# A change to a kernel

A Trainium2 kernel in raw Bass. Each change is traced through the code before it is run; then its result is given, and at the end why.

## The inputs

From the reference program:

~~~python
kernel_name = 'mk_perceiver_d2_seqx_r2_e4c3b0'
~~~

The reference program's inputs, by name, type and shape:

~~~text
x: float32 [1, 512, 512]
ctx_1024: float32 [1, 8192, 512]
mask_BxS2_bk0: bool [1, 8192]
mask_Bx1xSxS2_ik1: int32 [1, 1, 512, 8192]
L0_xattn_Wq: float32 [512, 512]
L0_xattn_bq: float32 [512]
L0_xattn_Wkv: float32 [1024, 512]
L0_xattn_bkv: float32 [1024]
L0_xattn_qn_w: float32 [32]
L0_xattn_qn_b: float32 [32]
L0_xattn_kn_w: float32 [32]
L0_xattn_kn_b: float32 [32]
L0_xattn_Wo: float32 [512, 512]
L0_xattn_bo: float32 [512]
L0_attn_w_qkv: float32 [512, 1536]
L0_attn_b_qkv: float32 [1536]
L0_attn_w_out: float32 [512, 512]
L0_attn_b_out: float32 [512]
L0_ffn_router: float32 [512, 8]
L0_ffn_W1: float32 [8, 512, 2048]
L0_ffn_W2: float32 [8, 2048, 512]
L1_xattn_Wq: float32 [512, 512]
L1_xattn_bq: float32 [512]
L1_xattn_Wk: float32 [512, 512]
L1_xattn_bk: float32 [512]
L1_xattn_Wv: float32 [512, 512]
L1_xattn_bv: float32 [512]
L1_xattn_Wo: float32 [512, 512]
L1_xattn_bo: float32 [512]
L1_attn_cantor_coords: float32 [1024]
L1_attn_Wq: float32 [512, 512]
L1_attn_Wk: float32 [512, 512]
L1_attn_Wv: float32 [512, 512]
L1_attn_Wo: float32 [512, 512]
L1_attn_bo: float32 [512]
L1_ffn_Wg: float32 [512, 8]
L1_ffn_W1: float32 [8, 512, 1024]
L1_ffn_W2: float32 [8, 1024, 512]
~~~

## The kernel

This version passes the check below. Parts that the changes do not touch are left out, as marked.

~~~python
from contextlib import ExitStack
import numpy as np
import concourse.bass as bass
from concourse import mybir
F32 = mybir.dt.float32
BF16 = mybir.dt.bfloat16
I32 = mybir.dt.int32
U8 = mybir.dt.uint8
ALU = mybir.AluOpType
ACT = mybir.ActivationFunctionType
AX = mybir.AxisListType
P = 128
D = 512
T = 512
NQ = T // P
DC = D // P
H = 16
HD = D // H
G = P // HD
S2 = 8192
KB = 512
NB = S2 // KB
KT_ = KB // P
E = 8
NR = 15
# ... lines 26 to 33 left out
C_N0, C_L0, C_N1, C_L1, C_NR, C_E, C_M = 0, 1, 32, 33, 64, 65, 81
def consts():
    p = np.arange(P)
# ... lines 37 to 42 stand in the diff
         "index": np.tile(p[:, None], (1, P)) * 1.0,
         "head_cols": (p[:, None] // HD == p[None, :] % G) / HD,
         "head_rows": (p[:, None] % HD == p[None, :] // HD) * 1.0,
         "pick": np.tile(pick[:, None], (1, P)), "rows": rows}
    return np.concatenate([c[k] for k in CONST], axis=1).astype(np.float32)
# ... lines 48 to 63 left out
    for _ in range(3):
        parts.append(a.astype(bf))
        a = a - parts[-1].astype(np.float32)
    return np.stack(parts, axis=-3)
class Attention:
    def __init__(self, name, wq, wk, wv, wo, bo, fixed=None, count=None, norm=False, row_mask=False):
        self.name, self.wq, self.wk, self.wv, self.wo, self.bo = name, wq, wk, wv, wo, bo
        self.fixed = fixed
# ... lines 72 to 89 left out
def wait_alone(eng, sem, value):
    eng.wait_ge(sem, value)
    eng.sem_inc(UNWAITED[0], 1)
def raised(nc, m, loops):
    fresh, m.fresh = m.fresh, []
    if not loops:
        return 0
    for j, sem in enumerate(fresh):
        (nc.gpsimd, nc.sync, nc.vector)[j % 3].sem_inc(sem, 1)
    nc.all_engine_barrier()
    return 1
# ... lines 101 to 118 left out
def active_blocks(nc, m, tag, flags, count, unmasked=None):
    steps_done, products_done, loaded = m.sem(tag + "_dve"), m.sem(tag + "_pe"), m.sem(tag + "_loaded")
    F, POS, LST, RF = m.small[0:NB, 80:81], m.small[0:NB, 82:83], m.small[0:NB, 84:84 + NB], m.small[:, 116:120]
    with nc.Block() as block:
        @block.sync
        def _(sp):
            if unmasked is None:
                sp.dma_start(m.CON[:, :, :], m.d["consts"].rearrange("p (k n) -> p k n", n=P)).then_inc(loaded, 16)
                sp.dma_start(m.KMW[0:NB, :], m.d["keymask"]).then_inc(loaded, 16)
                sp.wait_ge(loaded, 32)
                for t, src in ((m.VT[:, :, :], m.d["vectors"].rearrange("p (v c) -> p v c", c=4)),
                               (m.X[:, :, :], m.d["x"].rearrange("(t p) d -> p t d", p=P))):
                    sp.dma_start(t, src).then_inc(loaded, 16)
                sp.wait_ge(loaded, 64)
        @block.vector
        def _(dve):
# ... lines 135 to 168 left out
        def _(pe):
            t = nc.tensor
            k = 7
            if unmasked is not None:
# ... lines 173 to 176 left out
                for q in range(NQ):
                    t.matmul(m.bank[0][0:NB, 1 + q:2 + q], m.ones[:, 0:NB], RF[:, q:q + 1], start=False, stop=True,
                             skip_group_check=True)
# ... lines 180 to 190 left out
def normalise(nc, m, tag, L=None):
    steps_done, std_ready, transposed, copied = m.sem(tag + "_ln"), m.sem(tag + "_ln_sqrt"), m.sem(tag + "_ln_tr"), m.sem(tag + "_ln_xnt")
# ... lines 193 to 195 left out
    with nc.Block() as block:
        @block.sync
        def _(sp):
            if L is not None:
                for t, src, sem in ((m.WQ, L.wq, m.wq_loaded), (m.WK, L.wk, m.wkv_loaded), (m.WV, L.wv, m.wkv_loaded)):
                    sp.dma_start(t[:, :, :], m.d[src].rearrange("(c p) n -> p c n", p=P)).then_inc(sem, 16)
        @block.vector
        def _(dve):
            v = nc.vector
            for t in range(NQ):
                v.bn_stats(ST[:, 6 * t:6 * t + 6], m.X[:, t, :]).then_inc(steps_done, 1)
            dve.wait_ge(steps_done, 4)
            for t in range(NQ):
                v.bn_aggr(MV[:, 2 * t:2 * t + 2], ST[:, 6 * t:6 * t + 6]).then_inc(steps_done, 1)
            dve.wait_ge(steps_done, 8)
            v.tensor_scalar(SD, MV.rearrange("p (t k) -> p t k", k=2)[:, :, 1], 1e-5, None, ALU.add).then_inc(steps_done, 1)
            dve.wait_ge(std_ready, 1)
            v.reciprocal(SD, SD).then_inc(steps_done, 1)
            dve.wait_ge(steps_done, 10)
            for t in range(NQ):
                v.tensor_scalar(m.XN[:, t, :], m.X[:, t, :], MV[:, 2 * t:2 * t + 1], SD[:, t:t + 1],
                                ALU.subtract, ALU.mult).then_inc(steps_done, 1)
            for c in (0, 2):
                dve.wait_ge(transposed, c + 1)
                v.tensor_copy(m.XNT[:, c, :], m.bank[c][:, :]).then_inc(copied, 1)
        @block.scalar
        def _(act):
            act.wait_ge(steps_done, 9)
            nc.scalar.activation(SD, SD, ACT.Sqrt).then_inc(std_ready, 1)
            for c in (1, 3):
                act.wait_ge(transposed, c + 1)
                nc.scalar.activation(m.XNT[:, c, :], m.bank[c][:, :], ACT.Copy).then_inc(copied, 1)
            act.wait_ge(copied, DC)
        @block.tensor
        def _(pe):
            pe.wait_ge(steps_done, 14)
            for c in range(DC):
                for t in range(NQ):
                    last = nc.tensor.transpose(m.bank[c][:, t * P:(t + 1) * P], m.XN[:, t, c * P:(c + 1) * P], m.ident[:, :])
                last.then_inc(transposed, 1)
# ... lines 236 to 245 left out
def rows(g, n=HD):
    return slice(HD * g, HD * g + n)
def queries(nc, m, L):
    n = L.name
    steps_done, projected = m.sem(n + "_q_dve"), m.sem(n + "_q_pe")
# ... lines 251 to 331 left out
def row_maxima(nc, m, L):
    Q = queries(nc, m, L)
    m.fresh = []
# ... lines 335 to 363 left out
    B = raised(nc, m, dyn)
# ... lines 365 to 370 left out
    def load_context(eng, j, kbs):
        at = slice(L.count + 1 + j, L.count + 2 + j) if isinstance(j, int) else bass.ds(j + (L.count + 1), 1)
        b = eng.value_load(m.CTL[0:1, at], min_val=0, max_val=NB - 1)
        for kb in kbs:
            eng.dma_start(m.CT[:, :, kb * P:(kb + 1) * P],
                          m.d["ctx"][bass.ds(b, 1), :, :, kb * P:(kb + 1) * P].rearrange("a p c k -> (a p) c k")).then_inc(context_loaded[kb], 16)
    with nc.Block() as block:
        @block.sync
        def _(sp):
            nb = blocks_to_do(sp, m, L)
            def load_mask(j):
                b = sp.value_load(m.CTL[0:1, (bass.ds(j + (L.count + 1), 1) if not isinstance(j, int) else slice(j + L.count + 1, j + L.count + 2))],
                                  min_val=0, max_val=NB - 1)
                if L.row_mask:
                    sp.dma_start(m.MI[:, :, :], m.d["mask_q"][bass.ds(b, 1)].rearrange("a p t k -> (a p) t k")).then_inc(mask_loaded, 16)
                else:
                    sp.dma_start(m.KMW[:, :], m.d["keymask"][bass.ds(b, 1)].to_broadcast([P, KB // 4])).then_inc(mask_loaded, 16)
            def keep_keys(j, c):
                wait_alone(sp, keys_final, j * DC + c + 1 + B)
                sp.dma_start(m.KSAVE[one(j), :, c, :].rearrange("a p n -> (a p) n"), m.KF[:, c, :]).then_inc(keys_stored[c], 16)
            def keep_values(j, kb):
                wait_alone(sp, bank_read, j * NPROD + V_PROD + kb + 1 + B)
                sp.dma_start(m.VSAVE[one(j), :, kb, :].rearrange("a p n -> (a p) n"), m.V[:, kb, :]).then_inc(values_stored[kb], 16)
            if dyn:
                load_context(sp, 0, range(KT_))
                load_mask(0)
            else:
# ... lines 398 to 403 stand in the diff
                    keep_values(j, kb)
                for c in range(DC):
                    keep_keys(j, c)
            keep(0)
            def load_counted(i):
                with sp.If(i < NB // 4):
                    i4 = first_iterations(nc, i)
                    wait_alone(sp, counted, i * 4 * NQ + B)
                    for u in range(4):
                        sp.dma_start(m.COUNT[u], m.d["mask_q"][bass.ds(i4 * 4 + u, 1)].rearrange("a p t k -> (a p) t k")).then_inc(count_loaded[u], 16)
# ... lines 414 to 428 left out
        def _(pe):
# ... lines 430 to 525 left out
        def _(act):
# ... lines 527 to 689 left out
def shifts(nc, m, L):
    n = L.name
    steps_done, transposed, cleared, shifts_written = (m.sem(n + x) for x in ("_shift_dve", "_shift_tr", "_shift_zero", "_shift_copied"))
    m.wo_loaded = m.sem(n + "_wo")
    R, PART = m.small[:, 0:64], m.MXB
# ... lines 695 to 748 left out
    inverted, normalised, output_ready, x_added, chunk_ready = (m.sem(n + x) for x in ("_inv", "_norm", "_proj", "_x", "_biased"))
# ... lines 750 to 790 left out
def weighted_values(nc, m, L):
    M, O = shifts(nc, m, L), project_out(nc, m, L)
    m.fresh = []
    n = L.name + "_pv"
    mask_loaded, scores_ready, exp_ready, product_done, sum_taken = (m.sem(n + x) for x in ("_mask", "_scores", "_exp", "_product", "_psum"))
    added_up, bias_ready, sum_zeroed = (m.sem(n + x) for x in ("_acc", "_bias", "_zeroed"))
    keys_loaded = [m.sem(f"{n}_keys{c}") for c in range(DC)]
    steps = [(c, k) for c in range(DC) for k in range(KT_)]
# ... lines 799 to 803 left out
    B = raised(nc, m, dyn)
    with nc.Block() as block:
        @block.sync
        def _(sp):
            nb = blocks_to_do(sp, m, L)
            def load_mask(j):
                b = sp.value_load(m.CTL[0:1, (bass.ds(j + (L.count + 1), 1) if not isinstance(j, int) else slice(j + L.count + 1, j + L.count + 2))],
                                  min_val=0, max_val=NB - 1)
# ... lines 812 to 837 left out
        def _(pe):
            nb = blocks_to_do(pe, m, L)
            t = nc.tensor
            def times_values(i, s):
# ... lines 842 to 846 left out
                for g in range(G):
                    h = G * c + g
                    last = t.matmul(m.bank[6 + c % 2][rows(g), q0:q1], m.V[:, kt[k], HD * h:HD * h + HD],
                                    m.PE_[:, s % NP, g, q0:q1], start=k == 0, stop=k == KT_ - 1,
                                    skip_group_check=not dyn)
# ... lines 852 to 917 left out
        def _(pool):
            M.gpsimd(pool)
            O.gpsimd(pool)
        @block.scalar
        def _(act):
            nb = blocks_to_do(act, m, L)
            a = nc.scalar
            def exponentials(i, s):
                c, k = steps[s]
                q0, q1 = L.queries_of[kt[k]]
                act.wait_ge(product_done, i * NS + max(0, s - NP + 1) + B)
                act.wait_ge(sum_taken, i * NS + max(0, s - NP + 1) + B)
                for half in range(2):
                    act.wait_ge(scores_ready, (i * NS + s) * 2 + half + 1 + B)
                    a.activation(m.PE_[:, s % NP, 2 * half:2 * half + 2, q0:q1], m.pair[(2 * s + half) % 3][:, :, q0:q1],
                                 ACT.Exp).then_inc(exp_ready, 1)
            def body(i):
                for s in range(NS):
                    exponentials(i, s)
            M.scalar(act)
            over_blocks(act, L, nb, body)
            O.scalar(act)
        @block.vector
        def _(dve):
            nb = blocks_to_do(dve, m, L)
            v = nc.vector
            def bias(i, kb):
                dve.wait_ge(mask_loaded, i * 16 + 16 + B)
                if L.row_mask:
                    v.scalar_tensor_tensor(m.MBK[:, kb, :], m.MI[:, kb, :], 1.0, m.RNROW[:, :],
                                           ALU.is_equal, ALU.mult).then_inc(bias_ready, 1)
                else:
                    ks = slice(kb * P, (kb + 1) * P)
                    v.tensor_scalar(m.KEYROW[:, ks], m.KM[:, ks], m.rows[:, 0:1], m.rows[:, 1:2],
                                    ALU.mult, ALU.add).then_inc(bias_ready, 1)
            def body(i):
                def add_up(c):
                    dve.wait_ge(product_done, i * NS + KT_ * c + KT_ + B)
                    if dyn:
                        dve.wait_ge(added_up, i * DC + c + B)
                        v.tensor_tensor(m.OACC[:, c, :], m.OACC[:, c, :], m.bank[6 + c % 2], ALU.add).then_inc(added_up, 1)
                    else:
                        v.tensor_copy(m.OACC[:, c, :], m.bank[6 + c % 2]).then_inc(added_up, 1)
                for s, (c, k) in enumerate(steps):
# ... lines 962 to 965 left out
                    dve.wait_ge(exp_ready, (i * NS + s) * 2 + 2 + B)
# ... lines 967 to 970 left out
                    else:
                        v.tensor_tensor(dst, dst, m.PE_[:, s % NP, :, q0:q1], ALU.add).then_inc(sum_taken, 1)
# ... lines 973 to 982 left out
            over_blocks(dve, L, nb, body)
            O.vector(dve)
def attention(nc, m, L):
# ... lines 986 to 994 stand in the diff
    T1, T2 = s[:, 96:128], s[:, 128:160]
    MM = [s[:, 160:164], s[:, 164:168]]
    IX, AA, BB = s[:, 168:172], s[:, 172:176], s[:, 176:180]
    SM = s[:, 180:212]
    NE, RD, CU = s[0:E, 212:213], s[0:E, 213:214], s[0:E, 214:215]
    LE = s[0:E, 216:232]
    RK = s[:, 232:264]
    def r3(x):
        return x.rearrange("p (t e) -> p t e", e=E)
# ... lines 1004 to 1023 stand in the diff
            m.steps = 0
            def do(ins):
                m.steps += 1
                ins.then_inc(steps_done, 1)
                dve.wait_ge(steps_done, m.steps)
            dve.wait_ge(products_done, 1)
            do(v.tensor_copy(LG, m.bank[0][:, 0:32]))
            if probs:
# ... lines 1032 to 1034 left out
                dve.wait_ge(exp_ready, 1)
# ... lines 1036 to 1039 left out
            for k in range(2):
# ... lines 1041 to 1044 left out
                do(v.tensor_reduce(IX, r3(T2), AX.X, ALU.min))
                do(v.tensor_tensor(r3(ONE[k]), ramp8, bc(IX), ALU.is_equal))
                if k == 0:
# ... lines 1048 to 1054 stand in the diff
                do(v.reciprocal(BB, AA))
# ... lines 1056 to 1088 stand in the diff
            pe.wait_ge(router_loaded, 16)
            for q in range(NQ):
                for d in range(DC):
                    last = t.matmul(m.bank[0][:, E * q:E * q + E], m.XNT[:, d, q * P:(q + 1) * P], m.WR[:, d, :],
                                    start=d == 0, stop=d == DC - 1)
# ... lines 1094 to 1104 stand in the diff
            t.matmul(m.bank[4][:, 0:E], RD.to_broadcast([E, P]), m.before[0:E, 0:E], start=True, stop=True)
# ... lines 1106 to 1245 stand in the diff
                    for k in range(NF):
# ... lines 1247 to 1277 stand in the diff
        m.d = d
        m.mark = {}
        def sb(name, shape, dt=F32):
            return ctx.enter_context(nc.sbuf_tensor(name, shape, dt))
        m.open_sems, m.fresh = [], []
        def sem(name):
            m.open_sems.append(nc.alloc_semaphore(name=name))
            m.fresh.append(m.open_sems[-1])
            return m.open_sems[-1]
# ... lines 1287 to 1290 left out
        m.sem = sem
        m.X, m.XN, m.XNT = sb("X", [P, NQ, D]), sb("XN", [P, NQ, D]), sb("XNT", [P, DC, T])
        m.BIG = sb("BIG", [P, 8 * DC * KB])
        m.KF, m.CT, m.V = sb("KF", [P, DC, KB]), sb("CT", [P, DC, KB]), sb("V", [P, KT_, D])
# ... lines 1295 to 1302 stand in the diff
        m.COUNT = [big(2 + k).bitcast(I32).rearrange("p (q n) -> p q n", q=NQ) for k in range(4)]
        rest = 6 * DC * KB
        m.JUNK = m.BIG[:, rest:rest + 2 * KB].bitcast(BF16).rearrange("p (b n) -> p b n", n=KB)
# ... lines 1306 to 1312 left out
        m.MI, m.MB = m.MASK[:, 0].bitcast(I32), m.MASK[:, 1]
# ... lines 1314 to 1319 left out
        m.CON, m.VT = sb("CON", [P, len(CONST), P]), sb("VT", [P, len(VEC), 4])
        m.IDB, m.ONEB, m.PICK = (sb(x, [P, P], BF16) for x in ("IDB", "ONEB", "PICK"))
        m.KMW, m.KBIAS = sb("KM", [P, KB // 4], I32), sb("KBIAS", [P, KT_])
# ... lines 1323 to 1341 stand in the diff
        attention(nc, m, Attention("L0x", "L0x_wq", "L0x_wk", "L0x_wv", "L0x_wo", 0, count=C_N0, norm=True))
        layer_done()
# ... lines 1344 to 1351 stand in the diff
        layer_done()
# ... lines 1353 to 1360 stand in the diff
            def _(sp):
                sp.dma_start(out.rearrange("(t p) d -> p t d", p=P), m.X[:, :, :]).then_inc(stored, 16)
                sp.wait_ge(stored, 16)
        layer_done()
def laid_out(i):
# ... lines 1366 to 1375 left out
    d["L0x_wq"], d["L0x_wk"], d["L0x_wv"], d["L0x_wo"] = a["L0_xattn_Wq"].T, wkv[:D].T, wkv[D:].T, a["L0_xattn_Wo"].T
    w = a["L0_attn_w_qkv"]
    d["L0a_wq"], d["L0a_wk"], d["L0a_wv"], d["L0a_wo"] = w[:, :D], w[:, D:2 * D], w[:, 2 * D:], a["L0_attn_w_out"]
# ... lines 1379 to 1386 stand in the diff
           "zero": np.zeros(D, np.float32)}
    for x in ("qn_w", "qn_b", "kn_w", "kn_b"):
        vec[x] = np.tile(a[f"L0_xattn_{x}"], D // HD)
# ... lines 1390 to 1406 left out
~~~

## The check

Each version is built for the chip and then run in the instruction-level simulator with its race detector on. The run must end, and the outputs must be finite and agree with the reference within bounds. A version can fail by a data race, a semaphore race, a deadlock, NaN or inf, wrong values, a read of memory that it has not written, or a refusal by the build. The simulator fills memory that was never written with NaN and refuses most reads of bytes that still belong to an earlier tile.

## Change 1, to the kernel above

~~~diff
--- before.py
+++ after.py
@@ -37,6 +37,7 @@
     pick = (p % HD == 3) * 1.0
     rows = np.zeros((P, P))
     rows[:, 0], rows[:, 1] = -NEG * pick, np.where(pick > 0, NEG, 1.0)
+    rows[:, HD:2 * HD] = p[:, None] % HD == p[None, :HD]
     c = {"ident": np.eye(P), "group_mean": (p[:, None] // HD == p[None, :] // HD) / HD,
          "before": (p[:, None] < p[None, :]) * 1.0, "upto": (p[:, None] <= p[None, :]) * 1.0,
          "ones": np.ones((P, P)), "ramp": np.tile(p[None, :], (P, 1)) * 1.0,
@@ -398,6 +399,10 @@
                 sp.dma_start(m.MB[:, :, :], m.d["biases"][L.fixed, 0]).then_inc(mask_loaded, 16)
                 for j in range(BIAS_PARTS[L.fixed]):
                     sp.dma_start(m.MBF[j], m.d["bias_parts"][L.fixed, :, j]).then_inc(m.bias_loaded, 16)
+                if L.fixed == 0:
+                    slots_cleared = m.sem(n + "_slots")
+                    sp.dma_start(m.XS[:, :], m.d["zeros"].to_broadcast(list(m.XS.shape))).then_inc(slots_cleared, 16)
+                    sp.wait_ge(slots_cleared, 16)
                 return
             def keep(j):
                 for kb in range(KT_):
@@ -986,9 +991,19 @@
     normalise(nc, m, L.name, L)
     row_maxima(nc, m, L)
     weighted_values(nc, m, L)
-def route(nc, m, tag, router, probs):
-    parts_ready, rest_ready = m.sem(tag + "_parts12"), m.sem(tag + "_rests")
-    router_loaded, steps_done, products_done, exp_ready = m.sem(tag + "_router"), m.sem(tag + "_rt_dve"), m.sem(tag + "_rt_pe"), m.sem(tag + "_rt_act")
+def mixture(nc, m, tag, router, w1, w2, F, RS, probs, relu2):
+    NF = F // KB
+    XTRA = RS - P
+    steps_done, products_done, exp_ready, router_loaded = (m.sem(tag + x) for x in ("_rt_dve", "_rt_pe", "_rt_act", "_router"))
+    scattered, gathered = m.sem(tag + "_scattered"), [m.sem(f"{tag}_gathered{j}") for j in range(2 * NQ)]
+    m.fresh = []
+    w1_loaded, w2_loaded, hidden_ready, w2_used = ([m.sem(f"{tag}_{x}_{k}") for k in range(NF)] for x in ("w1", "w2", "h", "used"))
+    rows_loaded, transposed, tokens_copied = (m.sem(tag + x) for x in ("_rows", "_tr", "_tokens"))
+    activated, hidden_copied, extra_ready, extra_copied = (m.sem(tag + x) for x in ("_sigmoid", "_act", "_extra", "_extra_in"))
+    extra_summed, output_copied, extra_output_copied = (m.sem(tag + x) for x in ("_folded", "_yout", "_yextra"))
+    output_stored, extra_stored = m.sem(tag + "_ystored"), m.sem(tag + "_xstored")
+    B = raised(nc, m, True)
+    x_added = m.sem(tag + "_xadd")
     s = m.small
     LG = s[:, 0:32]
     ONE = [s[:, 32:64], s[:, 64:96]]
@@ -1004,20 +1019,22 @@
     def bc(x):
         return x.unsqueeze(2).to_broadcast([P, NQ, E])
     ramp8 = m.ramp[:, 0:E].unsqueeze(1).to_broadcast([P, NQ, E])
-    def second_part(act):
-        act.wait_ge(rest_ready, 1)
-        nc.scalar.activation(m.XP[1], m.PS[:, :, :], ACT.Copy).then_inc(parts_ready, 1)
+    GW = m.GW[:, :].rearrange("p (t k) -> p t k", k=2)
+    GS = m.GS[:, :].rearrange("p (t k) -> p t k", k=2)
+    slot = [m.BIG[:, k * DC * KB:(k + 1) * DC * KB].rearrange("p (c n) -> p c n", c=DC) for k in range(8)]
+    W1, W2 = slot[0:NF], slot[NF:2 * NF]
+    ROWS, ROWSX = m.CT[:, 0, :], m.CT[0:XTRA, 1, :]
+    XE = m.KF[:, :, :].rearrange("p c n -> p (c n)")[:, 0:DC * RS].rearrange("p (c n) -> p c n", n=RS)
+    EX = m.V[:, :, :].rearrange("p c n -> p (c n)")[:, 0:8 * RS].rearrange("p (a b n) -> p a b n", a=2, b=2)
+    HS = m.PB[:, :, :, :].rearrange("p a b n -> p (a b n)")[:, 0:4 * NF * RS].rearrange("p (a n) -> p a n", n=RS)
+    Y, YX4, YX = m.PS[:, 0, :], m.PS[:, 1, :], m.PS[0:XTRA, 2, :]
+    GY = m.ACC[:, :, :, :].rearrange("p a c n -> p (a c) n")
+    hidden = [m.pair[j][:, :, 0:2 * RS] for j in range(2)]
+    tokens = m.pair[2][:, :, 0:2 * RS]
+    YB, YXB = m.bank[6], m.bank[7]
+    slots = (NR + 1) * RS
+    XS, YS = (t[0:slots, :].rearrange("(r s) d -> r s d", s=RS) for t in (m.XS, m.YS))
     with nc.Block() as block:
-        @block.sync
-        def _(sp):
-            sp.dma_start(m.WR[:, :, :], m.d[router].rearrange("(c p) e -> p c e", p=P)).then_inc(router_loaded, 16)
-        @block.gpsimd
-        def _(pool):
-            R = m.PS[:, :, :]
-            pool.wait_ge(parts_ready, 1)
-            nc.gpsimd.tensor_tensor(R, m.XN[:, :, :], m.XP[0], ALU.subtract).then_inc(rest_ready, 1)
-            pool.wait_ge(parts_ready, 2)
-            nc.gpsimd.tensor_tensor(m.XP[2], R, m.XP[1], ALU.subtract).then_inc(rest_ready, 1)
         @block.vector
         def _(dve):
             v = nc.vector
@@ -1048,7 +1065,36 @@
                     do(v.scalar_tensor_tensor(T1, ONE[0], LOWEST, LG, ALU.mult, ALU.add))
             do(v.tensor_tensor(SM, ONE[0], ONE[1], ALU.add))
             m.mark["selected"] = m.steps
-            GW = m.GW[:, :].rearrange("p (t k) -> p t k", k=2)
+            if not probs:
+                do(v.tensor_tensor(AA, MM[1], MM[0], ALU.subtract))
+                m.mark["exp"] = m.steps
+            dve.wait_ge(products_done, 2)
+            do(v.tensor_copy(NE, m.bank[2][0:E, 0:1]))
+            do(v.tensor_scalar(RD, NE, float(RS), None, ALU.is_gt))
+            for k in range(2, -(-T // RS)):
+                do(v.scalar_tensor_tensor(RD, NE, float(RS * k), RD, ALU.is_gt, ALU.add))
+            m.mark["rounds"] = m.steps
+            do(v.tensor_copy(RK, m.bank[1][:, 0:32]))
+            do(v.tensor_scalar(T2, RK, float(RS), None, ALU.is_ge))
+            do(v.scalar_tensor_tensor(r3(RK), ramp8, float(RS), r3(RK), ALU.mult, ALU.add))
+            dve.wait_ge(products_done, 3)
+            do(v.tensor_scalar(CU, m.bank[3][0:E, 0:1], float(E), None, ALU.add))
+            do(v.tensor_scalar(LE, m.ramp[0:E, 0:16], CU, None, ALU.is_ge))
+            m.mark["of_round"] = m.steps
+            do(v.tensor_scalar(T1[:, 0:E], m.bank[4][:, 0:E], float(RS), float(RS * (E - 1)), ALU.mult, ALU.add))
+            do(v.scalar_tensor_tensor(T1[:, 0:E], m.ramp[:, 0:E], -float(RS), T1[:, 0:E], ALU.mult, ALU.add))
+            do(v.tensor_tensor(r3(T2), r3(T2), T1[:, 0:E].unsqueeze(1).to_broadcast([P, NQ, E]), ALU.mult))
+            do(v.tensor_tensor(RK, RK, T2, ALU.add))
+            for k in range(2):
+                do(v.tensor_tensor(T2, RK, ONE[k], ALU.mult))
+                do(v.tensor_reduce(GS[:, :, k], r3(T2), AX.X, ALU.add))
+            do(v.tensor_copy(m.GSI[:, :], m.GS[:, :]))
+            m.mark["slots"] = m.steps
+            do(v.tensor_scalar(m.CTL[0:1, C_NR:C_NR + 1], m.bank[5][0:1, 0:1], float(E), None, ALU.add))
+            do(v.tensor_copy(m.CTL[0:1, C_E:C_E + E], m.ramp[0:1, 0:E]))
+            dve.wait_ge(products_done, 4)
+            do(v.tensor_copy(m.CTL[0:1, C_E + E:C_E + 16], m.bank[6][0:1, E:16]))
+            m.mark["listed"] = m.steps
             if probs:
                 do(v.tensor_tensor(AA, MM[0], MM[1], ALU.add))
                 do(v.tensor_scalar(AA, AA, 1e-8, None, ALU.add))
@@ -1056,33 +1102,118 @@
                 do(v.tensor_tensor(GW[:, :, 0], MM[0], BB, ALU.mult))
                 do(v.tensor_tensor(GW[:, :, 1], MM[1], BB, ALU.mult))
             else:
-                do(v.tensor_tensor(AA, MM[1], MM[0], ALU.subtract))
-                m.mark["exp"] = m.steps
                 dve.wait_ge(exp_ready, 1)
                 do(v.tensor_scalar(BB, AA, 1.0, None, ALU.add))
                 do(v.reciprocal(BB, BB))
                 do(v.tensor_copy(GW[:, :, 0], BB))
                 do(v.tensor_tensor(GW[:, :, 1], AA, BB, ALU.mult))
-            dve.wait_ge(products_done, 2)
-            do(v.tensor_copy(NE, m.bank[2][0:E, 0:1]))
-            do(v.tensor_scalar(RD, NE, 0.0, None, ALU.is_gt))
-            for k in range(1, NQ):
-                do(v.scalar_tensor_tensor(RD, NE, float(P * k), RD, ALU.is_gt, ALU.add))
-            m.mark["rounds"] = m.steps
-            do(v.tensor_copy(RK, m.bank[1][:, 0:32]))
-            dve.wait_ge(products_done, 3)
-            do(v.tensor_copy(CU, m.bank[3][0:E, 0:1]))
-            do(v.tensor_scalar(LE, m.ramp[0:E, 0:16], CU, None, ALU.is_ge))
-            m.mark["of_round"] = m.steps
-            do(v.tensor_scalar(T1[:, 0:E], m.bank[4][:, 0:E], float(P), None, ALU.mult))
-            do(v.tensor_tensor(r3(RK), r3(RK), T1[:, 0:E].unsqueeze(1).to_broadcast([P, NQ, E]), ALU.add))
-            GS = m.GS[:, :].rearrange("p (t k) -> p t k", k=2)
-            for k in range(2):
-                do(v.tensor_tensor(T2, RK, ONE[k], ALU.mult))
-                do(v.tensor_reduce(GS[:, :, k], r3(T2), AX.X, ALU.add))
-            do(v.tensor_copy(m.CTL[0:1, C_NR:C_NR + 1], m.bank[5][0:1, 0:1]))
-            dve.wait_ge(products_done, 4)
-            do(v.tensor_copy(m.CTL[0:1, C_E:C_E + 16], m.bank[6][0:1, 0:16]))
+            nr = dve.value_load(m.CTL[0:1, C_NR:C_NR + 1], min_val=0, max_val=NR)
+            dve.wait_ge(transposed, 1 + B)
+            v.tensor_copy(XE[:, :, :].rearrange("p (a c) n -> p a (c n)", a=2), tokens).then_inc(tokens_copied, 1)
+            with dve.Fori(0, NR) as i:
+                with dve.If(i < nr):
+                    for k in range(NF):
+                        out = HS[:, 4 * k:4 * k + 4, :].rearrange("p (a b) n -> p a (b n)", a=2)
+                        ex = EX[:, k % 2]
+                        if relu2:
+                            dve.wait_ge(hidden_ready[k], i + 1 + B)
+                            v.tensor_scalar(ex, hidden[k % 2], 0.0, None, ALU.max).then_inc(activated, 1)
+                            dve.wait_ge(activated, i * NF + k + 1 + B)
+                            v.tensor_tensor(out, ex, ex, ALU.mult).then_inc(hidden_copied, 1)
+                        else:
+                            dve.wait_ge(activated, i * NF + k + 1 + B)
+                            v.tensor_tensor(out, ex, hidden[k % 2], ALU.mult).then_inc(hidden_copied, 1)
+                    dve.wait_ge(transposed, i + 2 + B)
+                    v.tensor_copy(XE[:, :, :].rearrange("p (a c) n -> p a (c n)", a=2), tokens).then_inc(tokens_copied, 1)
+                    if XTRA:
+                        dve.wait_ge(extra_ready, i + 1 + B)
+                        v.tensor_copy(YX4, YXB).then_inc(extra_copied, 1)
+                        dve.wait_ge(extra_stored, i * 16 + B)
+                        dve.wait_ge(extra_summed, i + 1 + B)
+                        v.tensor_copy(YX, YXB[0:XTRA, :]).then_inc(extra_output_copied, 1)
+            for q in range(NQ):
+                for k in range(2):
+                    j = 2 * q + k
+                    dve.wait_ge(gathered[j], 16)
+                    if k:
+                        dve.wait_ge(x_added, j)
+                    v.scalar_tensor_tensor(m.X[:, q, :], GY[:, j, :], m.GW[:, j:j + 1], m.X[:, q, :],
+                                           ALU.mult, ALU.add).then_inc(x_added, 1)
+            dve.wait_ge(x_added, 2 * NQ)
+        @block.sync
+        def _(sp):
+            sp.dma_start(m.WR[:, :, :], m.d[router].rearrange("(c p) e -> p c e", p=P)).then_inc(router_loaded, 16)
+            def load_w1(e, k):
+                sp.dma_start(W1[k], m.d[w1][e, k].rearrange("a p c n -> (a p) c n")).then_inc(w1_loaded[k], 16)
+            def load_w2(e, k):
+                sp.dma_start(W2[k], m.d[w2][e, k].rearrange("a p c n -> (a p) c n")).then_inc(w2_loaded[k], 16)
+            def load_rows(r):
+                sp.dma_start(ROWS, XS[r, 0:P, :].rearrange("a s d -> (a s) d")).then_inc(rows_loaded, 16)
+                if XTRA:
+                    sp.dma_start(ROWSX, XS[r, P:RS, :].rearrange("a s d -> (a s) d")).then_inc(rows_loaded, 16)
+            for k in range(NF):
+                load_w1(slice(0, 1), k)
+            for k in range(NF):
+                load_w2(slice(0, 1), k)
+            sp.wait_ge(scattered, 2 * NQ * 16)
+            load_rows(slice(0, 1))
+            nr = sp.value_load(m.CTL[0:1, C_NR:C_NR + 1], min_val=0, max_val=NR)
+            with sp.Fori(0, NR) as i:
+                with sp.If(i < nr):
+                    wait_alone(sp, transposed, i + 1 + B)
+                    load_rows(bass.ds(i + 1, 1))
+                    with sp.If(i + 1 < nr):
+                        e = bass.ds(sp.value_load(m.CTL[0:1, bass.ds(i + (C_E + 1), 1)], min_val=0, max_val=E - 1), 1)
+                        for k in range(NF):
+                            wait_alone(sp, hidden_ready[k], i + 1 + B)
+                            load_w1(e, k)
+                        for k in range(NF):
+                            wait_alone(sp, w2_used[k], i + 1 + B)
+                            load_w2(e, k)
+            wait_alone(sp, rows_loaded, nr * (32 if XTRA else 16) + (32 if XTRA else 16) + B)
+        @block.gpsimd
+        def _(pool):
+            pool.wait_ge(steps_done, m.mark["slots"])
+            for q in range(NQ):
+                for k in range(2):
+                    j = 2 * q + k
+                    nc.gpsimd.indirect_dma_start(m.XS[:, :], bass.IndirectOffsetOnAxis(ap=m.GSI[:, j:j + 1], axis=0),
+                                                 m.XN[:, q, :], None).then_inc(scattered, 16)
+            pool.wait_ge(steps_done, m.mark["listed"])
+            nr = pool.value_load(m.CTL[0:1, C_NR:C_NR + 1], min_val=0, max_val=NR)
+            if XTRA:
+                wait_alone(pool, extra_stored, nr * 16 + B)
+            wait_alone(pool, output_stored, nr * 16 + B)
+            for q in range(NQ):
+                for k in range(2):
+                    j = 2 * q + k
+                    nc.gpsimd.indirect_dma_start(GY[:, j, :], None, m.YS[:, :],
+                                                 bass.IndirectOffsetOnAxis(ap=m.GSI[:, j:j + 1], axis=0)).then_inc(gathered[j], 16)
+            pool.wait_ge(gathered[2 * NQ - 1], 16)
+        @block.scalar
+        def _(act):
+            act.wait_ge(steps_done, m.mark["exp"])
+            if probs:
+                nc.scalar.activation(LG, LG, ACT.Exp).then_inc(exp_ready, 1)
+            else:
+                nc.scalar.activation(AA, AA, ACT.Exp).then_inc(exp_ready, 1)
+            act.wait_ge(steps_done, m.mark["listed"])
+            nr = act.value_load(m.CTL[0:1, C_NR:C_NR + 1], min_val=0, max_val=NR)
+            with act.Fori(0, NR) as i:
+                with act.If(i < nr):
+                    if not relu2:
+                        for k in range(NF):
+                            act.wait_ge(hidden_ready[k], i + 1 + B)
+                            act.wait_ge(hidden_copied, i * NF + max(0, k - 1) + B)
+                            nc.scalar.activation(EX[:, k % 2], hidden[k % 2], ACT.Sigmoid).then_inc(activated, 1)
+                    act.wait_ge(output_stored, i * 16 + B)
+                    act.wait_ge(w2_used[NF - 1], i + 1 + B)
+                    nc.scalar.activation(Y, YB, ACT.Copy).then_inc(output_copied, 1)
+                    wait_alone(act, output_copied, i + 1 + B)
+                    act.dma_start(YS[bass.ds(i, 1), 0:P, :].rearrange("a s d -> (a s) d"), Y).then_inc(output_stored, 16)
+                    if XTRA:
+                        wait_alone(act, extra_output_copied, i + 1 + B)
+                        act.dma_start(YS[bass.ds(i, 1), P:RS, :].rearrange("a s d -> (a s) d"), YX).then_inc(extra_stored, 16)
         @block.tensor
         def _(pe):
             t = nc.tensor
@@ -1094,11 +1225,11 @@
             last.then_inc(products_done, 1)
             pe.wait_ge(steps_done, m.mark["selected"])
             for q in range(NQ):
+                last = t.matmul(m.bank[2][0:E, 0:1], r3(SM)[:, q, :], m.ones[:, 0:1], start=q == 0, stop=q == NQ - 1)
+            for q in range(NQ):
                 for b in range(q + 1):
-                    t.matmul(m.bank[1][:, E * q:E * q + E], (m.before if b == q else m.ones)[:, :], r3(SM)[:, b, :],
-                             start=b == 0, stop=b == q)
-            for q in range(NQ):
-                last = t.matmul(m.bank[2][0:E, 0:1], r3(SM)[:, q, :], m.ones[:, 0:1], start=q == 0, stop=q == NQ - 1)
+                    last = t.matmul(m.bank[1][:, E * q:E * q + E], (m.before if b == q else m.ones)[:, :], r3(SM)[:, b, :],
+                                    start=b == 0, stop=b == q)
             last.then_inc(products_done, 1)
             pe.wait_ge(steps_done, m.mark["rounds"])
             t.matmul(m.bank[3][0:E, 0:1], m.upto[0:E, 0:E], RD, start=True, stop=True)
@@ -1106,140 +1237,17 @@
             t.matmul(m.bank[5][0:1, 0:1], RD, m.ones[0:E, 0:1], start=True, stop=True).then_inc(products_done, 1)
             pe.wait_ge(steps_done, m.mark["of_round"])
             t.matmul(m.bank[6][0:1, 0:16], m.ones[0:E, 0:1], LE, start=True, stop=True).then_inc(products_done, 1)
-        @block.scalar
-        def _(act):
-            nc.scalar.activation(m.XP[0], m.XN[:, :, :], ACT.Copy).then_inc(parts_ready, 1)
-            if not probs:
-                second_part(act)
-            act.wait_ge(steps_done, m.mark["exp"])
-            if probs:
-                nc.scalar.activation(LG, LG, ACT.Exp).then_inc(exp_ready, 1)
-                second_part(act)
-            else:
-                nc.scalar.activation(AA, AA, ACT.Exp).then_inc(exp_ready, 1)
-def experts(nc, m, tag, w1, w2, F, relu2):
-    m.fresh = []
-    NF = F // KB
-    w1_loaded, w2_loaded = ([m.sem(f"{tag}_{w}_{k}") for k in range(NF)] for w in ("w1", "w2"))
-    token_hots_ready, weight_hots_ready, gather_ready, tokens_copied = (m.sem(tag + x) for x in ("_token_of_slot", "_weight_of_slot", "_gather", "_gathered"))
-    hidden_ready, hidden_copied, output_copied, scatter_ready = (m.sem(tag + x) for x in ("_h", "_act", "_yout", "_scatter"))
-    x_added, transposed, transposes_copied, output_ready, activated, slots_moved = (m.sem(tag + x) for x in ("_xadd", "_tr", "_trout", "_used", "_exp", "_dve"))
-    slot = [m.BIG[:, k * DC * KB:(k + 1) * DC * KB].rearrange("p (c n) -> p c n", c=DC) for k in range(8)]
-    W1, W2 = slot[0:4], slot[4:8]
-    DG, DW, XE = m.KF, m.V, m.CT[:, 0, :]
-    DGB = m.KF[:, :, 3 * P:4 * P].bitcast(BF16)[:, :, 0:P]
-    HT = m.PB[:, :, :, :].rearrange("p a b (c n) -> p (a b c) n", n=P)
-    HS = HT[:, 0:4 * NF, :]
-    EX = m.MI[:, :, :].bitcast(F32)
-    HR = m.MB
-    row = [m.CT[:, c, :].bitcast(BF16) for c in (1, 3)]
-    DT, WS, Y, YP = row[0][:, 0:T], m.small[:, 0:1], m.CT[:, 2, :], [row[1][:, 0:D], row[1][:, D:2 * D], row[0][:, T:T + D]]
-    weight_ready, parts_ready, rest_ready = m.sem(tag + "_weight"), m.sem(tag + "_yparts"), m.sem(tag + "_yrest")
-    B = raised(nc, m, True)
-    with nc.Block() as block:
-        @block.sync
-        def _(sp):
-            nr = sp.value_load(m.CTL[0:1, C_NR:C_NR + 1], min_val=0, max_val=NR)
-            with sp.Fori(0, NR) as i:
-                with sp.If(i < nr):
-                    e = sp.value_load(m.CTL[0:1, bass.ds(i + C_E, 1)], min_val=0, max_val=E - 1)
-                    for k in range(NF):
-                        wait_alone(sp, hidden_ready, i * NF + B)
-                        sp.dma_start(W1[k], m.d[w1][bass.ds(e, 1), :, k * KB:(k + 1) * KB].rearrange("a (c p) n -> p (a c) n", p=P)).then_inc(w1_loaded[k], 16)
-                    for k in range(NF):
-                        wait_alone(sp, output_ready, i * NF + B)
-                        sp.dma_start(W2[k], m.d[w2][bass.ds(e, 1), k * KB:(k + 1) * KB, :].rearrange("a (c p) n -> p (a c) n", p=P)).then_inc(w2_loaded[k], 16)
-        @block.vector
-        def _(dve):
-            v = nc.vector
-            nr = dve.value_load(m.CTL[0:1, C_NR:C_NR + 1], min_val=0, max_val=NR)
-            def token_hots(i):
-                for q in range(NQ):
-                    for k in range(2):
-                        j = 2 * q + k
-                        last = v.tensor_scalar(DG[:, q, P * k:P * k + P], m.ramp[:, :], m.GS[:, j:j + 1], None, ALU.is_equal)
-                last.then_inc(token_hots_ready, 1)
-                dve.wait_ge(token_hots_ready, i * 2 + 1 + B)
-                v.tensor_tensor(DGB, DG[:, :, 0:P], DG[:, :, P:2 * P], ALU.add).then_inc(token_hots_ready, 1)
-            def weight_hots(i):
-                for q in range(NQ):
-                    for k in range(2):
-                        j = 2 * q + k
-                        last = v.tensor_scalar(DW[:, q, P * k:P * k + P], m.ramp[:, :], m.GS[:, j:j + 1], m.GW[:, j:j + 1],
-                                               ALU.is_equal, ALU.mult)
-                last.then_inc(weight_hots_ready, 1)
-                dve.wait_ge(weight_hots_ready, i * 2 + 1 + B)
-                v.tensor_tensor(DW[:, :, 2 * P:3 * P], DW[:, :, 0:P], DW[:, :, P:2 * P], ALU.add).then_inc(weight_hots_ready, 1)
-                v.tensor_scalar(m.GS[:, :], m.GS[:, :], float(P), None, ALU.subtract).then_inc(slots_moved, 1)
-            token_hots(0)
-            weight_hots(0)
-            dve.wait_ge(gather_ready, 1 + B)
-            v.tensor_copy(XE, m.bank[1][:, :]).then_inc(tokens_copied, 1)
-            with dve.Fori(0, NR) as i:
-                with dve.If(i < nr):
-                    dve.wait_ge(gather_ready, i + 1 + B)
-                    dve.wait_ge(slots_moved, i + 1 + B)
-                    dve.wait_ge(token_hots_ready, i * 2 + 2 + B)
-                    token_hots(i + 1)
-                    for k in range(NF):
-                        hb = m.bank[2 + k % 2][:, :]
-                        out = HS[:, 4 * k:4 * k + 4, :].rearrange("p a n -> p (a n)")
-                        if relu2:
-                            dve.wait_ge(hidden_ready, i * NF + k + 1 + B)
-                            v.tensor_scalar(HR[:, k, :], hb, 0.0, None, ALU.max).then_inc(activated, 1)
-                            dve.wait_ge(activated, i * NF + k + 1 + B)
-                            v.tensor_tensor(out, HR[:, k, :], HR[:, k, :], ALU.mult).then_inc(hidden_copied, 1)
-                        else:
-                            dve.wait_ge(activated, i * NF + k + 1 + B)
-                            v.tensor_tensor(out, EX[:, k, :], hb, ALU.mult).then_inc(hidden_copied, 1)
-                    dve.wait_ge(transposed, i + 1 + B)
-                    dve.wait_ge(scatter_ready, i * NQ + B)
-                    v.tensor_reduce(WS, m.bank[1][:, :], AX.X, ALU.add).then_inc(weight_ready, 1)
-                    v.tensor_scalar(DT, m.bank[1][:, :], 0.0, None, ALU.is_gt).then_inc(transposes_copied, 1)
-                    dve.wait_ge(weight_hots_ready, i * 2 + 2 + B)
-                    weight_hots(i + 1)
-                    dve.wait_ge(output_ready, (i + 1) * NF + B)
-                    dve.wait_ge(weight_ready, i + 1 + B)
-                    v.tensor_scalar(YP[0], m.bank[0][:, :], WS, None, ALU.mult).then_inc(parts_ready, 1)
-                    v.tensor_scalar(Y, m.bank[0][:, :], WS, None, ALU.mult).then_inc(output_copied, 1)
-                    dve.wait_ge(output_copied, i + 1 + B)
-                    dve.wait_ge(parts_ready, i * 3 + 1 + B)
-                    v.tensor_tensor(Y, Y, YP[0], ALU.subtract).then_inc(rest_ready, 1)
-                    dve.wait_ge(rest_ready, i + 1 + B)
-                    v.tensor_copy(YP[1], Y).then_inc(parts_ready, 1)
-                    dve.wait_ge(parts_ready, i * 3 + 2 + B)
-                    v.tensor_tensor(YP[2], Y, YP[1], ALU.subtract).then_inc(parts_ready, 1)
-                    dve.wait_ge(gather_ready, i + 2 + B)
-                    dve.wait_ge(hidden_ready, i * NF + NF + B)
-                    v.tensor_copy(XE, m.bank[1][:, :]).then_inc(tokens_copied, 1)
-                    dve.wait_ge(x_added, i * NQ + B)
-                    for q in range(NQ):
-                        dve.wait_ge(scatter_ready, i * NQ + q + 1 + B)
-                        v.tensor_tensor(m.X[:, q, :], m.X[:, q, :], m.bank[4 + q][:, :], ALU.add).then_inc(x_added, 1)
-            wait_alone(dve, x_added, nr * NQ + B)
-        @block.scalar
-        def _(act):
-            if relu2:
-                return
-            nr = act.value_load(m.CTL[0:1, C_NR:C_NR + 1], min_val=0, max_val=NR)
-            with act.Fori(0, NR) as i:
-                with act.If(i < nr):
-                    for k in range(NF):
-                        act.wait_ge(hidden_ready, i * NF + k + 1 + B)
-                        nc.scalar.activation(EX[:, k, :], m.bank[2 + k % 2][:, :], ACT.Sigmoid).then_inc(activated, 1)
-        @block.tensor
-        def _(pe):
-            t = nc.tensor
+            def transposes(i):
+                pe.wait_ge(rows_loaded, i * (32 if XTRA else 16) + (32 if XTRA else 16) + B)
+                for d in range(DC):
+                    out = tokens[:, d // 2, (d % 2) * RS:(d % 2) * RS + RS]
+                    last = t.transpose(out[:, 0:P], ROWS[:, d * P:(d + 1) * P], m.ident[:, :])
+                    if XTRA:
+                        last = t.transpose(out[:, P:RS], ROWSX[:, d * P:(d + 1) * P], m.ident[0:XTRA, 0:XTRA])
+                last.then_inc(transposed, 1)
+            pe.wait_ge(steps_done, m.mark["listed"])
             nr = pe.value_load(m.CTL[0:1, C_NR:C_NR + 1], min_val=0, max_val=NR)
-            def gather(i):
-                pe.wait_ge(token_hots_ready, i * 2 + 2 + B)
-                for d in range(DC):
-                    for j in range(3):
-                        for q in range(NQ):
-                            last = t.matmul(m.bank[1][:, d * P:(d + 1) * P], m.XP[j][:, q, d * P:(d + 1) * P],
-                                            DGB[:, q, :], start=j + q == 0, stop=j == 2 and q == NQ - 1)
-                last.then_inc(gather_ready, 1)
-            gather(0)
+            transposes(0)
             with pe.Fori(0, NR) as i:
                 with pe.If(i < nr):
                     pe.wait_ge(tokens_copied, i + 1 + B)
@@ -1247,31 +1255,30 @@
                         pe.wait_ge(w1_loaded[k], i * 16 + 16 + B)
                         pe.wait_ge(hidden_copied, i * NF + max(0, k - 1) + B)
                         for f in range(4):
+                            out = hidden[k % 2][:, f // 2, (f % 2) * RS:(f % 2) * RS + RS]
                             for d in range(DC):
-                                last = t.matmul(m.bank[2 + k % 2][:, f * P:(f + 1) * P], W1[k][:, d, f * P:(f + 1) * P],
-                                                XE[:, d * P:(d + 1) * P], start=d == 0, stop=d == DC - 1)
-                        last.then_inc(hidden_ready, 1)
-                    pe.wait_ge(weight_hots_ready, i * 2 + 2 + B)
-                    for q in range(NQ):
-                        last = t.transpose(m.bank[1][:, q * P:(q + 1) * P], DW[:, q, 2 * P:3 * P], m.ident[:, :])
-                    last.then_inc(transposed, 1)
+                                last = t.matmul(out, W1[k][:, d, f * P:(f + 1) * P], XE[:, d, :], start=d == 0, stop=d == DC - 1)
+                        last.then_inc(hidden_ready[k], 1)
+                    transposes(i + 1)
                     pe.wait_ge(output_copied, i + B)
+                    if XTRA:
+                        pe.wait_ge(extra_output_copied, i + B)
                     for k in range(NF):
                         pe.wait_ge(w2_loaded[k], i * 16 + 16 + B)
                         pe.wait_ge(hidden_copied, i * NF + k + 1 + B)
+                        if XTRA:
+                            for f in range(4):
+                                last = t.matmul(YXB[rows(f), :], HS[:, 4 * k + f, P:RS], W2[k][:, f, :],
+                                                start=k == 0, stop=k == NF - 1, skip_group_check=True)
+                            if k == NF - 1:
+                                last.then_inc(extra_ready, 1)
                         for f in range(4):
-                            last = t.matmul(m.bank[0][:, :], HS[:, 4 * k + f, :], W2[k][:, f, :],
-                                            start=k + f == 0, stop=(k == NF - 1 and f == 3))
-                        last.then_inc(output_ready, 1)
-                    pe.wait_ge(transposes_copied, i + 1 + B)
-                    gather(i + 1)
-                    pe.wait_ge(x_added, i * NQ + B)
-                    for j in range(3):
-                        pe.wait_ge(parts_ready, i * 3 + j + 1 + B)
-                        for q in range(NQ):
-                            last = t.matmul(m.bank[4 + q][:, :], DT[:, q * P:(q + 1) * P], YP[j], start=j == 0, stop=j == 2)
-                            if j == 2:
-                                last.then_inc(scatter_ready, 1)
+                            last = t.matmul(YB, HS[:, 4 * k + f, 0:P], W2[k][:, f, :],
+                                            start=k + f == 0, stop=(k == NF - 1 and f == 3), skip_group_check=True)
+                        last.then_inc(w2_used[k], 1)
+                    if XTRA:
+                        pe.wait_ge(extra_copied, i + 1 + B)
+                        t.matmul(YXB[0:XTRA, :], m.fold[:, 0:XTRA], YX4, start=True, stop=True).then_inc(extra_summed, 1)
 def build(nc, d, out):
     with ExitStack() as ctx:
         m = Chip()
@@ -1295,8 +1302,6 @@
         m.PB, m.PS = sb("PB", [P, 2, G, T]), sb("PS", [P, G, T])
         m.ACC = sb("ACC", [P, 2, DC, T])
         m.OACC, m.DACC = m.ACC[:, 0], m.ACC[:, 1]
-        m.XP = [m.ACC[:, :, :, :].bitcast(BF16).rearrange("p a c n -> p (a c n)")[:, 0:3 * DC * KB].rearrange(
-            "p (j c n) -> p j c n", j=3, c=DC)[:, j] for j in range(3)]
         def big(k, n=1):
             return m.BIG[:, k * DC * KB:(k + n) * DC * KB]
         m.KW, m.SQ = (big(k).rearrange("p (c n) -> p c n", c=DC) for k in (0, 1))
@@ -1323,19 +1328,21 @@
         m.KM = m.KMW[:, :].bitcast(U8)
         m.MX, m.MXB, m.MXW = sb("MX", [P, H * NQ]), sb("MXB", [P, H * NQ], BF16), sb("MXW", [P, H * NQ])
         m.RA, m.RN, m.WR = sb("RA", [P, NQ]), sb("RN", [P, NQ]), sb("WR", [P, DC, E])
-        m.GS, m.GW = sb("GS", [P, 2 * NQ]), sb("GW", [P, 2 * NQ])
+        m.GS, m.GW, m.GSI = sb("GS", [P, 2 * NQ]), sb("GW", [P, 2 * NQ]), sb("GSI", [P, 2 * NQ], I32)
         m.UNMASKED = m.SUMS = sb("UNMASKED", [P, NQ, NB])
         m.EPS, m.MINUS1 = sb("EPS", [P, 1]), sb("MINUS1", [P, 1])
         m.small, m.CTL = sb("small", [P, 264]), sb("CTL", [1, C_M + NB + 1], I32)
         tiles = {k: m.CON[:, i, :] for i, k in enumerate(CONST)}
         m.ident, m.gmean, m.before, m.upto, m.ones, m.ramp, m.index, m.head_cols, m.head_rows, m.pick, m.rows = (
             tiles[k] for k in CONST)
+        m.fold = m.rows[:, HD:2 * HD]
         m.vec = lambda name: m.VT[:, VEC.index(name), :]
         banks = ctx.enter_context(nc.psum_tensor("banks", [P, 8, 512], F32))
         m.bank = [banks[:, i, :] for i in range(8)]
         m.pair = [banks[:, 2 * i:2 * i + 2, :] for i in range(3)]
         m.KSAVE = nc.dram_tensor("k_saved", (NB + 1, P, DC, KB), F32, kind="Internal").ap()
         m.VSAVE = nc.dram_tensor("v_saved", (NB + 1, P, KT_, D), F32, kind="Internal").ap()
+        m.XS, m.YS = (nc.dram_tensor(x, ((NR + 1) * (P + HD), D), F32, kind="Internal").ap() for x in ("x_slots", "y_slots"))
         UNWAITED[:] = [nc.alloc_semaphore(name="unwaited")]
         active_blocks(nc, m, "blocks0", None, C_N0)
         layer_done()
@@ -1344,8 +1351,7 @@
         attention(nc, m, Attention("L0a", "L0a_wq", "L0a_wk", "L0a_wv", "L0a_wo", 1, fixed=0))
         layer_done()
         normalise(nc, m, "L0f")
-        route(nc, m, "L0f", "L0f_router", False)
-        experts(nc, m, "L0f", "L0f_w1", "L0f_w2", 2048, False)
+        mixture(nc, m, "L0f", "L0f_router", "L0f_w1", "L0f_w2", 2048, P + HD, False, False)
         layer_done()
         active_blocks(nc, m, "blocks1", None, C_N1, m.UNMASKED[:, :, :])
         attention(nc, m, Attention("L1x", "L1x_wq", "L1x_wk", "L1x_wv", "L1x_wo", 2, count=C_N1, row_mask=True))
@@ -1353,8 +1359,7 @@
         attention(nc, m, Attention("L1a", "L1a_wq", "L1a_wk", "L1a_wv", "L1a_wo", 3, fixed=1))
         layer_done()
         normalise(nc, m, "L1f")
-        route(nc, m, "L1f", "L1f_router", True)
-        experts(nc, m, "L1f", "L1f_w1", "L1f_w2", 1024, True)
+        mixture(nc, m, "L1f", "L1f_router", "L1f_w1", "L1f_w2", 1024, P, True, True)
         stored = m.sem("stored")
         with nc.Block() as block:
             @block.sync
@@ -1379,8 +1384,11 @@
     for s, l in (("L1x", "L1_xattn"), ("L1a", "L1_attn")):
         for x in "qkvo":
             d[f"{s}_w{x}"] = a[f"{l}_W{x}"].T
-    d["L0f_router"], d["L0f_w1"], d["L0f_w2"] = a["L0_ffn_router"], a["L0_ffn_W1"], a["L0_ffn_W2"]
-    d["L1f_router"], d["L1f_w1"], d["L1f_w2"] = a["L1_ffn_Wg"], a["L1_ffn_W1"], a["L1_ffn_W2"]
+    d["L0f_router"], d["L1f_router"] = a["L0_ffn_router"], a["L1_ffn_Wg"]
+    for s, l in (("L0f", "L0_ffn"), ("L1f", "L1_ffn")):
+        d[f"{s}_w1"] = a[f"{l}_W1"].reshape(E, DC, P, -1, KB).transpose(0, 3, 2, 1, 4)
+        d[f"{s}_w2"] = a[f"{l}_W2"].reshape(E, -1, 4, P, D).transpose(0, 1, 3, 2, 4)
+    d["zeros"] = np.zeros((1, D), np.float32)
     b0, ba = a["L0_xattn_bkv"], a["L0_attn_b_qkv"]
     vec = {"L0x_bq": a["L0_xattn_bq"], "L0x_bk": b0[:D], "L0x_bv": b0[D:], "L0a_bq": ba[:D], "L0a_bk": ba[D:2 * D],
            "L0a_bv": ba[2 * D:], "L1x_bq": a["L1_xattn_bq"], "L1x_bk": a["L1_xattn_bk"], "L1x_bv": a["L1_xattn_bv"],
~~~

### Trace

1. The hunks in order.
- `consts`: `rows[:, 32:64]` gets a fold matrix, `p % 32 == j`.
- `row_maxima`, fixed layer 0: a DMA fills DRAM `m.XS` with zeros under `slots_cleared`.
- `route` and `experts` become `mixture`, one block. Its buffers are `BIG` (W1, W2), `CT` (ROWS, ROWSX), `KF` (XE), `V` (EX), `PB` (HS), `PS` (Y, YX4, YX) and `ACC` (GY), with banks 0 to 7.
- Vector: slot arithmetic, the `CTL` list, then the round loop and the final addition into `X`.
- Sync: weights and rows. Gpsimd: indirect scatter and gather. Scalar: Exp, Sigmoid, output copy and stores. Tensor: reordered counts, transposes, two products and the fold.
- `build`: `XP` goes; `GSI`, `fold`, `XS`, `YS` come; calls use RS = 160 and RS = 128. `laid_out`: weights reshaped, `zeros` added.

2. Is NR = 15 enough? For RS = 160 the rounds are 8 first rounds plus extras. 1024 assignments allow at most 8 + floor(1016/160) = 14 by the ceiling count. With an always-present first round per expert, the extras number at most 6, so 14 again. For RS = 128, 8 + 7 = 15. `load_rows(i + 1)` reaches row 15, and `slots` has NR + 1 = 16 rows.

3. Slot numbers. Rank r below RS gives r + e·RS, round e. For r ≥ RS, `T2` is 1 and adds RS·ex + RS·7 − RS·e, giving r + RS·(7 + ex), which is position r − RS counted from the start of round 8 + ex. `CU` is 8 plus the inclusive sum, and `LE` counts experts whose end is at most i, so entries 8 to 15 name the right expert. `range(2, 4)` covers 2·RS and 3·RS for both sizes. The arithmetic holds.

4. Weights. `reshape(E, DC, P, -1, KB).transpose(0, 3, 2, 1, 4)` is [E, NF, P, DC, KB], which agrees with `d[w1][e, k]` rearranged to (a p) c n. W2 becomes [E, NF, P, 4, D]. Four W1 and four W2 slots fill the eight of `BIG`; for NF = 2 only four are used.

5. View sizes at RS = 160: XE 640 of 2048 columns, EX 1280 of 2048, HS 4·4·160 = 2560 of 4096. `hidden` and `tokens` use 320 of 512 fp32 columns in each bank. `tokens` is banks 4 and 5, `hidden` banks 0 to 3, YB bank 6, YXB bank 7. All fit.

6. Do transposes overwrite route results in banks 4 and 5, or products overwrite bank 6? `pe.wait_ge(steps_done, m.mark["listed"])` precedes `transposes(0)`, and DVE's reads of banks 4, 5 and 6 all lie at or before "listed". That wait closes it.

7. Round 0, RS = 160, B = 1. The first `load_rows` brings `rows_loaded` to 33; `transposes(0)` waits for 33 and raises `transposed` to 2. DVE waits for `transposed` 2 and raises `tokens_copied` to 2; PE waits for 2. `hidden_ready[k]` goes to 2, ACT waits for 2, `activated` reaches k + 2, DVE waits for that and raises `hidden_copied`. PE's `max(0, k - 1)` lets product k = 2 write `hidden[0]` only after copy 0. `transposes(1)` waits for 65, supplied by `load_rows(1)`, itself issued after `transposed` 2. No cycle. In a middle round i = 4 the same values shift by 4·32, 4·NF and 4; after the last, round nr − 1, one unused row block has been loaded and SP waits for it with `nr * 32 + 32 + B`.

8. XE and HS reuse. DVE overwrites XE after `transposed` i + 2 + B, raised by a PE transpose that follows the round's W1 products; the Trainium skill's TensorE page states that matmuls complete in program order. HS for the next round is written only after a later `hidden_ready`, following the W2 products. W1 reload waits on `hidden_ready[k]`, W2 reload on `w2_used[k]`. Ordered.

9. The extra 32 rows. Four groups in YXB go to `rows(f)`, separate quadrants, so each `start=k == 0` clears only its own quadrant's bits. DVE copies bank 7 to YX4 after `extra_ready`; PE folds after `extra_copied`; DVE reads partitions 0 to 31 after `extra_summed`; the next round's PE write waits on `extra_output_copied, i + B`. YX is protected by `extra_stored`, Y by `output_stored`. Fold columns 32 to 63 of `rows` sum the four quadrants. This holds.

10. DRAM traffic. XS is zeroed and waited for in an earlier block, so unused slots are finite. Each scatter waits for `m.mark["slots"]`, and its indices are unique. `sp.wait_ge(scattered, 2 * NQ * 16)` asks for the full 128. Gathers follow `output_stored` and `extra_stored` at nr·16 + 1, and every gathered slot lies in a stored round. DVE waits on each `gathered[j]`.

11. Who orders each engine's read of `CTL`? DVE writes `v.tensor_copy(m.GSI...)`, then sets `m.mark["slots"]`, and only afterwards runs `do(v.tensor_scalar(m.CTL[0:1, C_NR:C_NR + 1], ...))`, with two list copies up to `m.mark["listed"]`. Gpsimd, scalar and tensor each wait for "listed" before `value_load`. DVE has waited on its own steps.

12. Sync has no such line. Its sequence is weights, `sp.wait_ge(scattered, 2 * NQ * 16)`, `load_rows(slice(0, 1))`, then `nr = sp.value_load(m.CTL[0:1, C_NR:C_NR + 1], ...)`. Does `scattered` at 128 imply the `C_NR` write? Scatter DMAs are issued after `steps_done >= slots`, one step before that write. Gpsimd's wait for "listed" comes after all eight scatters in its program, so their increments carry nothing of it. `load_rows` waits for nothing. No chain runs from DVE's write to SP's read.

13. Could another edge close it? SP's later list load sits behind `wait_alone(sp, transposed, i + 1 + B)`, and PE had waited for "listed", so that read is ordered; but `nr` is loaded before the loop. The barrier in `raised` precedes the whole block. The removed code read `CTL` in a block of its own after `route`; the merged block drops that boundary. In time, eight scatters at about 2 µs of fixed cost each probably outlast one DVE step, so the number read is likely right, yet nothing orders it. The Trainium skill's overview says engines synchronize only through semaphores.

14. Remaining places: the semaphores made before `m.fresh = []` (`scattered`, `gathered` among them) are waited without B, and `x_added` is made after `raised`; counts agree. GPSIMD touches only SBUF and DRAM. DVE products take at most one PSUM input each. Lines elided around the probability branch cannot add a wait on sync, whose block is printed whole.

15. Weighing: one fault stands, SP's unordered read of `CTL[C_NR]` against DVE's write, present in both mixtures. Values would most likely be right, so the race detector is what would report it. The residual doubt is whether a register load counts as a tracked access. The forecast is a data race.

Verdict before the run: it fails with a data race (chance of passing: 23 in 100).

### Result

The version failed with a data race.

~~~text
RaceCondition: Single-core race (core 0)
READ(CTL) without proper synchronization with prior op WRITE(CTL) which is DVE instruction #569, but this READ is only synchronized with DVE instructions through #568.
Prior Instruction I-4870 : DVE TensorScalarPtr wait:S[L0f_rt_dve]>=35 out=[dt.int32@CTL_set+64:[[98, 1], [1, 1]]] in=[dt.float32@banks_set+2560:[[4096, 1], [1, 1]], 8] op0=AluOpType.add reverse0=False op1=AluOpType.bypass reverse1=False apply_transpose=False is_tensor_scalar_addr=False is_scalar_tensor_tensor=False is_tensor_tensor_scan=False negate_second_output=False  update:S[L0f_rt_dve]++1
Current Instruction I-4977 :  SP TensorLoad out=[R[SP_tmp_load_CTL_4976]] in=[dt.int32@CTL_set+64:[[98, 1], [1, 1]]] 
~~~

## Trying a fix

Step 12 found this fault. DVE #569 (I-4870) is the `C_NR` write, from bank 5; its own wait is `L0f_rt_dve` 35. SP's load I-4977 is covered only through #568, the index copy behind "slots". SP needs the "listed" wait, as the other readers have; no other reader lacks it.

~~~diff
--- before.py
+++ after.py
@@ -1158,4 +1158,5 @@
             sp.wait_ge(scattered, 2 * NQ * 16)
             load_rows(slice(0, 1))
+            sp.wait_ge(steps_done, m.mark["listed"])
             nr = sp.value_load(m.CTL[0:1, C_NR:C_NR + 1], min_val=0, max_val=NR)
             with sp.Fori(0, NR) as i:
~~~

The wait orders SP's `C_NR` load, and its later list loads, after all three `CTL` writes. DVE reaches "listed" needing only route products and `router_loaded`, which SP issues first, so no cycle appears. Later increments of `steps_done` follow the counted ones, because `do` waits for each step. The mark is set before the sync block is written. The remaining risk is a second fault in the round loop or gathers, which this race hid. Chance of passing: 80 in 100.

The patched version passed the check.

The run confirms the order that SP's load of `C_NR` lacked; the patched version was not run on a chip. The patch cures the fault and keeps the merged block. SP still issues the first rows ahead of the wait, and gives up only an earlier load of `nr`. Making the scatters wait for "listed" would also serve, but would order them after list writes that they do not read.

The forecast's "needing only route products and `router_loaded`" is false for L1f: there `dve.wait_ge(exp_ready, 1)` also comes before "listed". ACT raises it with nothing from SP beyond `router_loaded`, which SP issues first, so no cycle follows.

## Why change 1 failed

The rule that decides the case is the one step 13 takes from the Trainium skill's overview: engines synchronize only through semaphores. So a register load by one engine needs an order, through one wait or a chain of them, after another engine's write whose bytes it is to read.

In the passing kernel the same load stood in `experts`, in a block after the one in `route` that wrote `CTL`, and the `nc.all_engine_barrier()` in `raised` stood between the two, so the load was ordered. The change puts that barrier ahead of both.

On a chip the overview gives no order without a semaphore, and a stale count would give SP a wrong number of rounds, while the other engines run the right one. The scatters probably outlast one DVE step, so harm is possible but unproved (not run).

The trace in hindsight. Step 12 decided the case and holds. The result settles step 15's doubt: a register load is a tracked access. Step 13's timing is an estimate and was not run.

Step 15's "present in both mixtures" is shown by the message only for L0f; for L1f it rests on the same code, which the one added wait serves in both.

Step 10 did not ask what the check does with rows of YS that no round stores. The patched version passed without zeroing them, in keeping with that step's finding that every gathered slot lies in a stored round.

To carry over. When two blocks are merged into one, list every access that the old boundary or a barrier between them ordered across engines, register loads of control words among them. Check that for each a wait, or a chain of waits through other engines, reaches the write itself rather than a step just before it.
